# A change to a kernel

A Trainium2 kernel in raw Bass. Each change is traced through the code before it is run; then its result is given, and at the end why.

## The inputs

From the reference program:

~~~python
kernel_name = 'mk_adaln_ffn_d2_seqx_r8_e472f6'
~~~

The reference program's inputs, by name, type and shape:

~~~text
x: float32 [32, 128, 128]
cond_1024: float32 [32, 128]
L0_cond_gate_w: float32 [384, 4]
L0_cond_gate_b: float32 [4]
L0_cond_time_w: float32 [128, 8]
L0_cond_time_b: float32 [8]
L0_cond_ew1: float32 [4, 128, 512]
L0_cond_eb1: float32 [4, 512]
L0_cond_ew2: float32 [4, 512, 128]
L0_cond_eb2: float32 [4, 128]
L0_cond_sw1: float32 [128, 512]
L0_cond_sb1: float32 [512]
L0_cond_sw2: float32 [512, 128]
L0_cond_sb2: float32 [128]
L0_ffn_w_router: float32 [128, 8]
L0_ffn_w_gating: float32 [128, 8]
L0_ffn_w_gate: float32 [8, 128, 512]
L0_ffn_w_up: float32 [8, 128, 512]
L0_ffn_w_down: float32 [8, 512, 128]
L1_cond_W_router: float32 [8, 256]
L1_cond_router_bias: float32 [8]
L1_cond_s_w1: float32 [2, 256, 128]
L1_cond_s_w3: float32 [2, 256, 128]
L1_cond_s_w2: float32 [2, 128, 256]
L1_cond_r_w1: float32 [8, 128, 128]
L1_cond_r_w2: float32 [8, 128, 128]
L1_ffn_U1: float32 [128, 32]
L1_ffn_V1: float32 [32, 512]
L1_ffn_b1: float32 [512]
L1_ffn_U2: float32 [512, 32]
L1_ffn_V2: float32 [32, 128]
L1_ffn_b2: float32 [128]
~~~

## The kernel

This version passes the check below.

~~~python
from contextlib import ExitStack
import concourse.bass as bass
from concourse import mybir
ALU = mybir.AluOpType
ACT = mybir.ActivationFunctionType
F32 = mybir.dt.float32
F32R = mybir.dt.float32r
AX = mybir.AxisListType.X
P = 128
NB = 32
NT = NB * P
BLK = 512
NBLK = NT // BLK
SEG = (0, 42, 86, 128)
LAG = 5
NH = LAG + 1
NS = 4
NZ = 4
SM = {}
_at = 0
for _name, _n in [("gw", 12), ("tw", 8), ("wrx", 8), ("wrt", 8), ("rw", 16), ("gb", 4), ("tb", 8), ("rb", 8),
                  ("eb1", 16), ("sb1", 4), ("eb2", 4), ("sb2", 1), ("b1", 4), ("b2", 1), ("cond", 32),
                  ("tri8", 64), ("tri4", 16), ("m1", 1), ("m2", 1), ("ident", 128), ("ones", 128)]:
    SM[_name] = (_at, _at + _n)
    _at += _n
SMALL = _at
AW = 1024
BW = 1536
CW = 3584
FW = 1280
class Engine:
    def __init__(self, sem):
        self.sem, self.n, self.queue, self.seen = sem, 0, [], {}
    def wait(self, *marks):
        for m in marks:
            if m is not None and self.seen.get(id(m[0]), 0) < m[1]:
                self.seen[id(m[0])] = m[1]
                self.queue.append(lambda e, m=m: e.wait_ge(m[0], m[1]))
    def do(self, fn):
        self.n += 1
        self.queue.append(lambda e: fn(e).then_inc(self.sem, 1))
        return self.sem, self.n
    def go(self, fn):
        self.queue.append(fn)
    def last(self):
        return self.sem, self.n
    def run(self, e):
        for fn in self.queue:
            fn(e)
class Flow:
    def __init__(self, sem):
        self.sem, self.n = sem, 0
    def dma(self, eng, out, in_):
        self.n += 16
        eng.go(lambda e: e.dma_start(out, in_).then_inc(self.sem, 16))
        return self.sem, self.n
class Banks:
    def __init__(self, banks):
        self.banks, self.k, self.freed = banks, 0, [None] * len(banks)
    def take(self):
        i = self.k % len(self.banks)
        self.k += 1
        return i, self.banks[i]
class Item:
    def __init__(self, kind, blk, ex, f, last):
        self.kind, self.blk, self.ex, self.f, self.last = kind, blk, ex, f, last
        self.lo, self.hi = 0, P
        if kind == "A" and ex == 2:
            self.hi = SEG[2]
        if kind == "A" and ex == 3:
            self.lo = SEG[1]
        self.w = self.hi - self.lo
        self.n = 4 * self.w
def pause(n):
    for _ in range(n):
        yield
def plan():
    items = []
    for pair in range(0, NBLK, 2):
        for blk in (pair, pair + 1):
            items += [Item("A", blk, 0, f, f == 3) for f in range(4)]
        for blk in (pair, pair + 1):
            for ex in range(1, 5):
                items += [Item("A", blk, ex, f, f == 3) for f in range(4)]
    for ex in range(8):
        for blk in range(NBLK):
            items += [Item("B", blk, ex, f, f == 3) for f in range(4)]
    for blk in range(NBLK):
        items += [Item("S", blk, f // 2, f % 2, False) for f in range(4)]
        items += [Item("R", blk, e, 0, e == 7) for e in range(8)]
        if blk:
            items += [Item("F", blk - 1, 0, f, f == 3) for f in range(4)]
    items += [None] * (LAG + 4)
    items += [Item("F", NBLK - 1, 0, f, f == 3) for f in range(4)]
    return items
def build(nc, x_d, small_d, wa_d, wb_d, wc_d, wf_d, scr_d, out_d):
    with ExitStack() as ctx:
        def sb(name, shape, dt=F32, c=None):
            return (c or ctx).enter_context(nc.sbuf_tensor(name, shape, dt))
        def flow(name):
            return Flow(ctx.enter_context(nc.semaphore(name)))
        pe, act, dve, pool, sp = [Engine(ctx.enter_context(nc.semaphore("s_" + n)))
                                  for n in ("pe", "act", "dve", "pool", "sp")]
        XT = sb("XT", [P, NBLK, BLK])
        XH = sb("XH", [P, NBLK, BLK], F32R)
        XL = sb("XL", [P, NBLK, BLK], F32R)
        sm = sb("sm", [P, SMALL])
        WBH = sb("WBH", [P, 2, BW], F32R)
        WBL = sb("WBL", [P, 2, BW], F32R)
        ST = sb("ST", [P, 2, BW])
        CWB = sb("CWB", [P, 2, 4 * BLK])
        Sg = sb("Sg", [P, NS, BLK])
        Hf = sb("Hf", [P, NS, BLK])
        HH = sb("HH", [P, NH, BLK], F32R)
        HL = sb("HL", [P, NH, BLK], F32R)
        TMP = sb("TMP", [P, 2, BLK])
        CB = sb("CB", [P, 2, BLK])
        LR = sb("LR", [P, NB, 16])
        TP = sb("TP", [P, NB, 8])
        WG = sb("WG", [P, NB, 4])
        Gs = sb("Gs", [P, 3, NB])
        Gm = sb("Gm", [P, 3, NB])
        sc = sb("sc", [P, NB])
        q0 = sb("q0", [P, 1024])
        q1 = sb("q1", [P, 1024])
        q2 = sb("q2", [P, 256])
        q3 = sb("q3", [P, 256])
        q4 = sb("q4", [P, 128])
        r0 = sb("r0", [P, 32])
        r1 = sb("r1", [P, 32])
        r2 = sb("r2", [P, 32])
        actx = ctx.enter_context(ExitStack())
        WAH = sb("WAH", [P, 5, AW], F32R, actx)
        WAL = sb("WAL", [P, 5, AW], F32R, actx)
        actx.close()
        WCH = sb("WCH", [P, CW], F32R)
        WCL = sb("WCL", [P, CW], F32R)
        U1H = sb("U1H", [P, P], F32R)
        U1L = sb("U1L", [P, P], F32R)
        V1H = sb("V1H", [P, BLK], F32R)
        V1S = sb("V1S", [P, BLK], F32R)
        U2S = sb("U2S", [P, 4, 4, 32], F32R)
        V2H = sb("V2H", [P, P], F32R)
        V2L = sb("V2L", [P, P], F32R)
        PH = sb("PH", [P, BLK], F32R)
        PS = sb("PS", [P, BLK], F32R)
        QS = sb("QS", [P, BLK], F32R)
        ps = [ctx.enter_context(nc.psum_tensor(f"ps{i}", [P, BLK], F32)) for i in range(8)]
        zb = Banks(ps[0:NZ])
        ob = Banks(ps[NZ:NZ + 2])
        ab = Banks(ps[NZ + 2:8])
        fx = [flow(f"f_x{i}") for i in range(NBLK)]
        fsm = flow("f_sm")
        fst = [flow("f_st0"), flow("f_st1")]
        fwa = [flow(f"f_wa{i}") for i in range(6)]
        fscr = [flow(f"f_scr{i}") for i in range(4)]
        fcb = [flow(f"f_cb{i}") for i in range(8)]
        fout = flow("f_out")
        def S(name):
            return sm[:, SM[name][0]:SM[name][1]]
        def col(name, i=0):
            a = SM[name][0] + i
            return sm[:, a:a + 1]
        def mm(ps_, w, x, start, stop):
            pe.go(lambda e: e.matmul(ps_, w, x, start=start, stop=stop))
        def mm_last(ps_, w, x, start, stop):
            return pe.do(lambda e: e.matmul(ps_, w, x, start=start, stop=stop))
        def matmuls(out, pairs, start=True, stop=True):
            for k, (w, x) in enumerate(pairs):
                f = mm_last if k == len(pairs) - 1 else mm
                mark = f(out, w, x, start and k == 0, stop and k == len(pairs) - 1)
            return mark
        def split(eng_hi, eng_lo, src, hi, lo, ready, free):
            eng_hi.wait(*ready, *free)
            if eng_hi is act:
                h = act.do(lambda e: e.activation(hi, src, ACT.Copy))
            else:
                h = eng_hi.do(lambda e: e.tensor_copy(hi, src))
            eng_lo.wait(h, *ready, *free)
            low = eng_lo.do(lambda e: e.tensor_tensor(lo, src, hi.bitcast(F32), ALU.subtract))
            return h, low
        m_x = [None] * NBLK
        m_x[0] = fx[0].dma(sp, XT[:, 0, :], x_d[:, 0:BLK])
        stage_a = [ST[:, 0, 0:AW], ST[:, 1, 0:AW], CWB[:, 0, 0:AW], CWB[:, 0, AW:2 * AW], CWB[:, 1, 0:AW]]
        m_wa0 = [fwa[0].dma(sp, stage_a[0][:, 0:512], wa_d[:, 0:512])]
        m_sm = fsm.dma(sp, sm[:, :], small_d)
        m_wa0.append(fwa[1].dma(sp, stage_a[0][:, 512:AW], wa_d[:, 512:AW]))
        m_x[1] = fx[1].dma(sp, XT[:, 1, :], x_d[:, BLK:2 * BLK])
        m_wa = [None, fst[1].dma(sp, stage_a[1], wa_d[:, AW:2 * AW])]
        for b in range(2, NBLK):
            m_x[b] = fx[b].dma(sp, XT[:, b, :], x_d[:, b * BLK:(b + 1) * BLK])
        for i in range(2, 5):
            m_wa.append(fwa[i].dma(sp, stage_a[i], wa_d[:, i * AW:(i + 1) * AW]))
        act.wait(m_sm)
        m_sc = act.do(lambda e: e.activation(sc[:, :], S("cond"), ACT.Silu))
        m_split_x = [None] * NBLK
        m_split_x[0] = split(dve, dve, XT[:, 0, :], XH[:, 0, :], XL[:, 0, :], [m_x[0]], [])
        m_wA = [[None, None] for _ in range(5)]
        for h in range(2):
            c = slice(h * 512, h * 512 + 512)
            m_wA[0][h] = split(dve, dve if h == 0 else pool, stage_a[0][:, c], WAH[:, 0, c], WAL[:, 0, c],
                               [m_wa0[h]], [])
        m_split_x[1] = split(dve, pool, XT[:, 1, :], XH[:, 1, :], XL[:, 1, :], [m_x[1]], [])
        m_stage = [m_wA[0][0] + m_wA[0][1], None]
        def prep_a():
            for i in range(1, 5):
                for h in range(2):
                    c = slice(h * 512, h * 512 + 512)
                    m_wA[i][h] = split(act, pool, stage_a[i][:, c], WAH[:, i, c], WAL[:, i, c], [m_wa[i]], [])
                    yield
            m_stage[1] = m_wA[1][0] + m_wA[1][1]
            for g, r in ((0, (2, 3)), (1, (4,))):
                m_cwread[g] = [m for i in r for mm_ in m_wA[i] for m in mm_]
        def stage(slot, cols, src):
            assert m_stage[slot]
            sp.wait(*m_stage[slot])
            m_stage[slot] = None
            return fst[slot].dma(sp, ST[:, slot, 0:cols], src)
        def prep_x():
            for b in range(2, NBLK):
                m_split_x[b] = split(dve, pool, XT[:, b, :], XH[:, b, :], XL[:, b, :], [m_x[b]], [])
                yield from pause(4)
        m_wB = {}
        m_wC = {}
        last_up = {}
        last_down = {}
        m_cw = {}
        m_out = []
        m_acc = [None, None]
        m_tmp = [None, None]
        m_xt = [None] * NBLK
        m_feat = [list(m_split_x[b]) if m_split_x[b] else None for b in range(NBLK)]
        cbf = [None, None]
        m_cwread = {}
        m_g = [None]
        m_scr = {}
        free_sg = [None] * NS
        free_hf = [[] for _ in range(NS)]
        free_h = [None] * NH
        k_tmp = [0]
        def dv(fn, *marks):
            dve.wait(*marks, dve.last())
            return dve.do(fn)
        def bc(ap, axis, shape):
            return ap.unsqueeze(axis).to_broadcast(shape)
        def gates():
            xv = XT[:, :, :].rearrange("p k n -> p (k n)").rearrange("p (b t) -> p b t", t=P)
            for k in range(3):
                dve.wait(*m_x, m_sm)
                dve.do(lambda e, k=k: e.tensor_reduce(Gs[:, k, :], xv[:, :, SEG[k]:SEG[k + 1]], AX, ALU.add))
                if k < 2:
                    yield
            h_, p_, w_ = Gs[:, 0, :], Gs[:, 1, :], Gs[:, 2, :]
            dv(lambda e: e.tensor_tensor(r0[:, :], h_, p_, ALU.add))
            dv(lambda e: e.tensor_tensor(r1[:, :], w_, p_, ALU.add))
            dv(lambda e: e.tensor_tensor(r2[:, :], r0[:, :], w_, ALU.add))
            dv(lambda e: e.tensor_scalar(Gm[:, 0, :], r2[:, :], 1.0 / 128, None, ALU.mult))
            dv(lambda e: e.tensor_scalar(Gm[:, 1, :], r0[:, :], 1.0 / 86, None, ALU.mult))
            dv(lambda e: e.tensor_scalar(Gm[:, 2, :], r1[:, :], 1.0 / 86, None, ALU.mult))
            yield
            gp = q0[:, 0:384].rearrange("p (k b e) -> p k b e", k=3, e=4)
            gw = S("gw").rearrange("p (k e) -> p k e", k=3)
            for k in range(3):
                m_gp = dv(lambda e, k=k: e.tensor_tensor(gp[:, k, :, :], bc(Gm[:, k, :], 2, [P, NB, 4]),
                                                         bc(gw[:, k, :], 1, [P, NB, 4]), ALU.mult))
            mp = q0[:, 384:640].rearrange("p (b e) -> p b e", e=8)
            m_mp = dv(lambda e: e.tensor_tensor(mp, bc(sc[:, :], 2, [P, NB, 8]), bc(S("tw"), 1, [P, NB, 8]),
                                                ALU.mult), m_sc)
            tp = q0[:, 640:896].rearrange("p (b e) -> p b e", e=8)
            m_tp = dv(lambda e: e.tensor_tensor(tp, bc(S("cond"), 2, [P, NB, 8]), bc(S("wrt"), 1, [P, NB, 8]),
                                                ALU.mult))
            yield from pause(5)
            i, bk = ab.take()
            pe.wait(m_mp, ab.freed[i])
            matmuls(bk[:, 0:128], [(S("ones"), q0[:, k * 128:k * 128 + 128]) for k in range(3)])
            m_gl = matmuls(bk[:, 128:384], [(S("ones"), q0[:, 384:640])])
            j, bj = ab.take()
            pe.wait(m_tp, ab.freed[j])
            m_t = matmuls(bj[:, 0:256], [(S("ones"), q0[:, 640:896])])
            yield
            v4 = lambda a: a.rearrange("p (b e) -> p b e", e=4)
            t = v4(q2[:, 0:128])
            s = v4(q2[:, 128:256])
            mod = q3[:, 0:256].rearrange("p (b e) -> p b e", e=8)
            dv(lambda e: e.tensor_tensor(t, v4(bk[:, 0:128]), bc(S("gb"), 1, [P, NB, 4]), ALU.add), m_gl)
            ab.freed[i] = dv(lambda e: e.tensor_tensor(mod, bk[:, 128:384].rearrange("p (b e) -> p b e", e=8),
                                                       bc(S("tb"), 1, [P, NB, 8]), ALU.add))
            ab.freed[j] = dv(lambda e: e.tensor_copy(TP[:, :, :], bj[:, 0:256].rearrange(
                "p (b e) -> p b e", e=8)), m_t)
            dv(lambda e: e.scalar_tensor_tensor(out=s, in0=mod[:, :, 0:4], scalar=1.0, in1=t, op0=ALU.add,
                                                op1=ALU.mult))
            dv(lambda e: e.tensor_tensor(t, s, mod[:, :, 4:8], ALU.add))
            dv(lambda e: e.tensor_reduce(r0[:, :], t, AX, ALU.max))
            m = dv(lambda e: e.tensor_tensor(s, t, bc(r0[:, :], 2, [P, NB, 4]), ALU.subtract))
            act.wait(m)
            m = act.do(lambda e: e.activation(t, s, ACT.Exp))
            yield
            dv(lambda e: e.tensor_reduce(r0[:, :], t, AX, ALU.add), m)
            dv(lambda e: e.reciprocal(r1[:, :], r0[:, :]))
            dv(lambda e: e.tensor_tensor(s, t, bc(r1[:, :], 2, [P, NB, 4]), ALU.mult))
            yield
            rank(s, S("tri4"), NB, 4, v4(q3[:, 0:128]))
            dv(lambda e: e.scalar_tensor_tensor(out=t, in0=v4(q3[:, 0:128]), scalar=1.5, in1=s, op0=ALU.is_lt,
                                                op1=ALU.mult))
            yield
            dv(lambda e: e.tensor_reduce(r0[:, :], t, AX, ALU.add))
            dv(lambda e: e.tensor_scalar(r1[:, :], r0[:, :], 1e-8, None, ALU.add))
            dv(lambda e: e.reciprocal(r2[:, :], r1[:, :]))
            m_g[0] = dv(lambda e: e.tensor_tensor(WG[:, :, :], t, bc(r2[:, :], 2, [P, NB, 4]), ALU.mult))
        def rank(s, tri, nt, ne, out):
            n = nt * ne * ne
            shape = [P, nt, ne, ne]
            v = lambda a: a[:, 0:n].rearrange("p (t e j) -> p t e j", e=ne, j=ne)
            tv = tri.rearrange("p (e j) -> p e j", e=ne)
            sj, se = bc(s, 2, shape), bc(s, 3, shape)
            dv(lambda e: e.tensor_tensor(v(q0), sj, se, ALU.is_equal))
            dv(lambda e: e.tensor_tensor(q1[:, 0:n].rearrange("p (t k) -> p t k", t=nt),
                                         q0[:, 0:n].rearrange("p (t k) -> p t k", t=nt),
                                         bc(tri, 1, [P, nt, ne * ne]), ALU.mult))
            dv(lambda e: e.tensor_tensor(v(q0), sj, se, ALU.is_gt))
            dv(lambda e: e.tensor_tensor(q0[:, 0:n], q0[:, 0:n], q1[:, 0:n], ALU.add))
            dv(lambda e: e.tensor_reduce(out, v(q0), AX, ALU.add))
        def spread(layer, g, m_w):
            yield from pause(3)
            i, bk = ab.take()
            pe.wait(m_w, ab.freed[i])
            m = pe.do(lambda e: e.transpose(bk[:, 0:P], q4[:, :], S("ident")))
            yield
            m = ab.freed[i] = dv(lambda e: e.tensor_copy(q3[:, 0:P], bk[:, 0:P]), m)
            sp.wait(m)
            m_scr[layer, g] = fscr[2 * layer + g].dma(sp, scr_d[layer, g], q3[:, 0:P])
            m_q3[0] = m_scr[layer, g]
        m_q3 = [None]
        def load_cw(g, ex):
            sp.wait(m_scr[0, g], *m_cwread.get(g, []))
            src = scr_d[0, g].rearrange("(e t) k -> e (t k)", e=8)[ex].partition_broadcast(P)
            m_cw[g, ex] = fcb[g].dma(sp, CWB[:, g, :], src)
        def load_gate(blk, ex):
            sp.wait(m_scr[1, blk // 4], *m_cwread.get(("r", ex), []))
            src = scr_d[1, blk // 4].rearrange("(e t) k -> e (t k)", e=8)[ex][
                (blk % 4) * BLK:(blk % 4) * BLK + BLK].partition_broadcast(P)
            m_cw["r", blk, ex] = fcb[ex].dma(sp, CWB[:, ex // 4, (ex % 4) * BLK:(ex % 4) * BLK + BLK], src)
        def route0(g):
            v = LR[:, 16 * g:16 * g + 16, :].rearrange("p t (c e) -> p t c e", c=2)
            s4 = [P, 16, 2, 8]
            u = q2[:, 0:256].rearrange("p (t c e) -> p t c e", c=2, e=8)
            w = q3[:, 0:256].rearrange("p (t c e) -> p t c e", c=2, e=8)
            ra, rb = r0[:, 0:32].rearrange("p (t c) -> p t c", c=2), r1[:, 0:32].rearrange("p (t c) -> p t c", c=2)
            dv(lambda e: e.tensor_reduce(ra, v, AX, ALU.max))
            m = dv(lambda e: e.tensor_tensor(u, v, bc(ra, 3, s4), ALU.subtract))
            act.wait(m, m_q3[0])
            dve.wait(m_q3[0])
            act.do(lambda e: e.activation(w[:, :, 0, :], u[:, :, 0, :], ACT.Exp))
            m = act.do(lambda e: e.activation(w[:, :, 1, :], u[:, :, 1, :], ACT.Exp, scale=10.0))
            yield
            dv(lambda e: e.tensor_reduce(ra, w, AX, ALU.add), m)
            dv(lambda e: e.reciprocal(rb, ra))
            dv(lambda e: e.tensor_tensor(u, w, bc(rb, 3, s4), ALU.mult))
            yield
            c = q3[:, 0:128].rearrange("p (t e) -> p t e", e=8)
            dv(lambda e: e.tensor_tensor(c, u[:, :, 0, :], u[:, :, 1, :], ALU.mult))
            dv(lambda e: e.tensor_reduce(r0[:, 0:16], c, AX, ALU.add))
            dv(lambda e: e.tensor_scalar(r1[:, 0:16], r0[:, 0:16], 1e-9, None, ALU.add))
            dv(lambda e: e.reciprocal(r2[:, 0:16], r1[:, 0:16]))
            m = dv(lambda e: e.tensor_tensor(q4[:, :].rearrange("p (e t) -> p t e", e=8), c,
                                             bc(r2[:, 0:16], 2, [P, 16, 8]), ALU.mult))
            yield
            yield from spread(0, g, m)
            load_cw(g, 0)
        def route1(g):
            v = LR[:, 16 * g:16 * g + 16, 0:8]
            s3 = [P, 16, 8]
            s = q2[:, 0:128].rearrange("p (t e) -> p t e", e=8)
            sel = q2[:, 128:256].rearrange("p (t e) -> p t e", e=8)
            rk = q3[:, 0:128].rearrange("p (t e) -> p t e", e=8)
            a = q3[:, 128:256].rearrange("p (t e) -> p t e", e=8)
            act.wait(dve.last())
            m = act.do(lambda e: e.activation(s, v, ACT.Sigmoid))
            yield
            dv(lambda e: e.tensor_tensor(sel, s, bc(S("rb"), 1, s3), ALU.add), m, m_q3[0])
            rank(sel, S("tri8"), 16, 8, rk)
            yield
            dv(lambda e: e.tensor_scalar(rk, rk, 1.5, None, ALU.is_lt))
            dv(lambda e: e.tensor_tensor(sel, rk, s, ALU.mult))
            dv(lambda e: e.tensor_reduce(r0[:, 0:16], sel, AX, ALU.add))
            dv(lambda e: e.tensor_scalar(r1[:, 0:16], r0[:, 0:16], 1e-9, None, ALU.add))
            dv(lambda e: e.reciprocal(r2[:, 0:16], r1[:, 0:16]))
            dv(lambda e: e.tensor_scalar(r0[:, 0:16], r0[:, 0:16], 1e-9, None, ALU.is_gt))
            yield
            dv(lambda e: e.tensor_tensor(r1[:, 0:16], r0[:, 0:16], r2[:, 0:16], ALU.mult))
            dv(lambda e: e.tensor_scalar(r2[:, 0:16], r0[:, 0:16], -0.5, 0.5, ALU.mult, ALU.add))
            dv(lambda e: e.tensor_tensor(a, s, bc(r1[:, 0:16], 2, s3), ALU.mult))
            dv(lambda e: e.tensor_tensor(s, a, bc(r2[:, 0:16], 2, s3), ALU.add))
            m = dv(lambda e: e.tensor_tensor(q4[:, :].rearrange("p (e t) -> p t e", e=8), s, rk, ALU.mult))
            yield
            yield from spread(1, g, m)
        def prep_b(ex):
            slot = ex % 2
            m = stage(slot, BW, wb_d[ex])
            m_wB[ex] = [None] * 3
            for k in range(3):
                yield
                c = slice(k * 512, k * 512 + 512)
                m_wB[ex][k] = split(dve, pool, ST[:, slot, c], WBH[:, slot, c], WBL[:, slot, c], [m],
                                    [last_down.get(("B", ex - 2))])
            m_stage[slot] = m_wB[ex][2]
        def prep_c():
            free = [last_down["A"]]
            for k in range(2):
                m = stage(k, 768, wc_d[:, k * 768:k * 768 + 768])
                pool.wait(m)
                m2 = pool.do(lambda e, k=k: e.tensor_scalar(ST[:, k, 512:768], ST[:, k, 512:768], 0.5, None,
                                                            ALU.mult))
                yield
                for c0, c1 in ((0, 512), (512, 768)):
                    mk = split(dve, pool, ST[:, k, c0:c1], WCH[:, k * 768 + c0:k * 768 + c1],
                               WCL[:, k * 768 + c0:k * 768 + c1], [m, m2], free)
                    yield
                m_stage[k] = mk
            for k in range(2):
                m = stage(k, 1024, wc_d[:, 1536 + k * 1024:2560 + k * 1024])
                for h in range(2):
                    a = 1536 + k * 1024 + h * 512
                    mk = split(dve, pool, ST[:, k, h * 512:h * 512 + 512], WCH[:, a:a + 512],
                               WCL[:, a:a + 512], [m], free)
                    yield
                m_stage[k] = mk
            m = stage(0, FW, wf_d)
            mk = split(dve, pool, ST[:, 0, 0:128], U1H[:, :], U1L[:, :], [m], free)
            yield
            dve.wait(m, *free)
            m1 = dve.do(lambda e: e.tensor_copy(V1H[:, :], ST[:, 0, 128:640]))
            dve.wait(m, m1, *free)
            m1 = dve.do(lambda e: e.scalar_tensor_tensor(
                out=V1S[:, :], in0=V1H[:, :].bitcast(F32), scalar=col("m2"), in1=ST[:, 0, 128:640], op0=ALU.mult,
                op1=ALU.add))
            yield
            u2 = ST[:, 0, 640:1152].rearrange("p (f r c) -> p f r c", f=4, r=4)
            pool.wait(m, *free)
            for r in (0, 2):
                mu = pool.do(lambda e, r=r: e.tensor_copy(U2S[:, :, r, :], u2[:, :, r, :]))
            pool.wait(mu)
            for r in (1, 3):
                mu = pool.do(lambda e, r=r: e.tensor_tensor(U2S[:, :, r, :], u2[:, :, r, :],
                                                            U2S[:, :, r - 1, :].bitcast(F32), ALU.subtract))
            yield
            mv = split(dve, pool, ST[:, 0, 1152:1280], V2H[:, :], V2L[:, :], [m], free)
            m_stage[0] = [m1, mu, *mv]
            m_wC["all"] = [mv[1], m1]
        def xs(it):
            if it.w == P:
                return XH[:, it.blk, :], XL[:, it.blk, :]
            return [t[:, it.blk, :].rearrange("p (b t) -> p b t", t=P)[:, :, it.lo:it.hi] for t in (XH, XL)]
        def three(wh, wl, xh, xl):
            return [(wh, xh), (wh, xl), (wl, xh)]
        def first(it, out, wcols, ready):
            wh, wl = wcols
            i, bk = zb.take()
            pe.wait(*ready, zb.freed[i])
            o = bk[:, 0:it.n]
            if it.w != P:
                o = o.rearrange("p (b t) -> p b t", t=it.w)
            xh, xl = xs(it)
            out.append((i, bk, matmuls(o, three(wh, wl, xh, xl))))
        def up(it):
            it.z = []
            if it.kind == "A":
                a = it.f * P
                first(it, it.z, (WAH[:, it.ex, a:a + P], WAL[:, it.ex, a:a + P]),
                      [*m_wA[it.ex][0], *m_feat[it.blk]])
            elif it.kind == "B":
                for k in range(2):
                    a = k * 512 + it.f * P
                    s = it.ex % 2
                    first(it, it.z, (WBH[:, s, a:a + P], WBL[:, s, a:a + P]),
                          [*m_wB[it.ex][k], *m_feat[it.blk]])
            elif it.kind == "S":
                for k in range(2):
                    a = it.ex * 768 + k * 256 + it.f * P
                    first(it, it.z, (WCH[:, a:a + P], WCL[:, a:a + P]), [*m_wC["all"], *m_feat[it.blk]])
            elif it.kind == "R":
                a = 1536 + it.ex * 256
                first(it, it.z, (WCH[:, a:a + P], WCL[:, a:a + P]), m_feat[it.blk])
            else:
                i, bk = zb.take()
                assert m_pblk[0] == it.blk
                pe.wait(m_p[0], zb.freed[i])
                it.z.append((i, bk, matmuls(bk[:, :], [(V1S[:, it.f * P:it.f * P + P], PS[:, :])])))
            if it.kind == "F":
                m_ps[0] = pe.last()
            else:
                last_up[it.blk] = pe.last()
        n_read = [0] * 8
        def middle(it, k):
            s, n = k % NS, it.n
            i, bk, m_z = it.z[0]
            f_hf = free_hf[s]
            if it.kind in ("A", "F"):
                fn = ACT.Gelu_apprx_tanh
                if it.kind == "F":
                    bias = col("b1", it.f)
                elif it.ex == 0:
                    bias = col("sb1", it.f)
                else:
                    bias = col("eb1", 4 * (it.ex - 1) + it.f)
                act.wait(m_z, m_sm, *f_hf)
                it.h = zb.freed[i] = act.do(lambda e: e.activation(Hf[:, s, 0:n], bk[:, 0:n], fn, bias=bias))
                return
            act.wait(m_z, free_sg[s])
            fn = ACT.Gelu if it.kind == "R" else ACT.Silu
            m = zb.freed[i] = act.do(lambda e: e.activation(Sg[:, s, :], bk[:, :], fn))
            if it.kind == "R":
                q = CWB[:, it.ex // 4, (it.ex % 4) * BLK:(it.ex % 4) * BLK + BLK]
                pool.wait(m, m_cw["r", it.blk, it.ex], *f_hf)
                it.h = pool.do(lambda e: e.tensor_tensor(Hf[:, s, :], Sg[:, s, :], q, ALU.mult))
                m_cwread["r", it.ex] = [it.h]
                n_read[it.ex] += 1
            else:
                j, bj, m_u = it.z[1]
                dve.wait(m, m_u, *f_hf)
                it.h = zb.freed[j] = dve.do(lambda e: e.tensor_tensor(Hf[:, s, :], bj[:, :], Sg[:, s, :], ALU.mult))
            free_sg[s] = it.h
        def parts(it, k):
            s, hs, n = k % NS, k % NH, it.n
            on_act = it.kind in ("B", "S", "F") or (it.kind == "A" and k % 2) or (it.kind == "R" and k % 2)
            it.parts = split(act if on_act else dve, dve, Hf[:, s, 0:n], HH[:, hs, 0:n], HL[:, hs, 0:n],
                             [it.h], [free_h[hs]])
            free_hf[s] = list(it.parts)
        unit = {}
        def down(it, k):
            hs, n = k % NH, it.n
            if it.kind == "A":
                a = 512 + it.f * P
                key, w, ready = "A", (WAH[:, it.ex, a:a + P], WAL[:, it.ex, a:a + P]), m_wA[it.ex][1]
            elif it.kind == "B":
                a = 1024 + it.f * P
                key, w, ready = "B", (WBH[:, it.ex % 2, a:a + P], WBL[:, it.ex % 2, a:a + P]), m_wB[it.ex][2]
            elif it.kind == "F":
                key, w, ready = "F", None, []
            else:
                a = it.ex * 768 + 512 + it.f * P if it.kind == "S" else 1536 + it.ex * 256 + P
                key, w, ready = "C", (WCH[:, a:a + P], WCL[:, a:a + P]), []
            new = key not in unit
            if new:
                r = ab if key == "F" else ob
                unit[key] = (r,) + r.take()
                pe.wait(unit[key][0].freed[unit[key][1]])
            r, i, bk = unit[key]
            pe.wait(*it.parts, *ready)
            if key == "F":
                u = U2S[:, it.f, :, :].rearrange("p r c -> p (r c)")
                pairs = [(u, HH[:, hs, :]), (u, HL[:, hs, :])]
            else:
                pairs = three(*w, HH[:, hs, 0:n], HL[:, hs, 0:n])
            m = free_h[hs] = matmuls(bk[:, 0:n], pairs, start=new, stop=it.last)
            if it.kind == "A":
                last_down["A"] = m
            if it.kind == "B":
                last_down["B", it.ex] = m
            if it.last:
                del unit[key]
                it.o = (r, i, bk, m)
                return True
        def finish(it):
            r, i, bk, m = it.o
            c = it.blk % 2
            t = k_tmp[0] % 2
            n, w = it.n, it.w
            if it.kind == "A":
                if it.ex == 0:
                    dve.wait(m, m_sm, *(cbf[c] or []))
                    m_acc[c] = r.freed[i] = dve.do(lambda e: e.tensor_scalar(CB[:, c, :], bk[:, :], col("sb2"), None,
                                                                             ALU.add))
                    return
                ex = it.ex - 1
                k_tmp[0] += 1
                dve.wait(m, m_g[0], m_tmp[t])
                wg = WG[:, 4 * it.blk:4 * it.blk + 4, ex:ex + 1].to_broadcast([P, 4, w])
                v = lambda a: a[:, 0:n].rearrange("p (b t) -> p b t", t=w)
                md = r.freed[i] = dve.do(lambda e: e.scalar_tensor_tensor(
                    out=v(TMP[:, t, :]), in0=v(bk), scalar=col("eb2", ex), in1=wg, op0=ALU.add, op1=ALU.mult))
                acc = CB[:, c, :].rearrange("p (b t) -> p b t", t=P)[:, :, it.lo:it.hi]
                pool.wait(md, m_acc[c])
                m_acc[c] = m_tmp[t] = pool.do(lambda e: e.tensor_tensor(acc, acc, v(TMP[:, t, :]), ALU.add))
                if it.ex == 4:
                    gens.append(close_a(it.blk))
            elif it.kind == "B":
                k_tmp[0] += 1
                g = it.blk // 4
                q = CWB[:, g, (it.blk % 4) * BLK:(it.blk % 4) * BLK + BLK]
                dve.wait(m, m_cw[g, it.ex], m_tmp[t])
                md = r.freed[i] = dve.do(lambda e: e.tensor_tensor(TMP[:, t, :], bk[:, :], q, ALU.mult))
                m_cwread[g] = [md]
                if it.blk % 4 == 3:
                    if it.ex < 7:
                        load_cw(g, it.ex + 1)
                    else:
                        for e in range(4 * g, 4 * g + 4):
                            m_cwread["r", e] = [md]
                xt = XT[:, it.blk, :]
                pool.wait(md, m_xt[it.blk])
                m_tmp[t] = m_xt[it.blk] = pool.do(lambda e: e.tensor_tensor(xt, xt, TMP[:, t, :], ALU.add))
                if it.ex == 7:
                    gens.append(close_b(it.blk))
            elif it.kind == "R":
                gens.append(close_c(it))
            else:
                gens.append(close_f(it))
        def close_a(blk):
            c = blk % 2
            m = m_acc[c]
            yield from pause(2)
            parts_ = split(act, dve, CB[:, c, :], XH[:, blk, :], XL[:, blk, :], [m], [last_up[blk]])
            m_feat[blk] = list(parts_)
            yield
            i, bk = ab.take()
            pe.wait(m, m_sm, ab.freed[i])
            for t in range(4):
                mk = matmuls(bk[:, t * 16:t * 16 + 16], [(CB[:, c, t * P:t * P + P], S("rw"))])
            cbf[c] = [*parts_, mk]
            yield
            dve.wait(mk)
            ab.freed[i] = dve.do(lambda e: e.tensor_copy(LR[:, 4 * blk:4 * blk + 4, :],
                                                         bk[:, 0:64].rearrange("p (t e) -> p t e", e=16)))
            if blk % 4 == 3:
                yield
                yield from route0(blk // 4)
        def close_b(blk):
            yield
            parts_ = split(act, dve, XT[:, blk, :], XH[:, blk, :], XL[:, blk, :], [m_xt[blk]], [last_up[blk]])
            m_feat[blk] = list(parts_)
            yield
            i, bk = ab.take()
            pe.wait(m_xt[blk], ab.freed[i])
            for t in range(4):
                mk = matmuls(bk[:, t * 8:t * 8 + 8], [(XT[:, blk, t * P:t * P + P], S("wrx"))])
            yield
            dve.wait(mk)
            ab.freed[i] = dve.do(lambda e: e.tensor_tensor(
                LR[:, 4 * blk:4 * blk + 4, 0:8], bk[:, 0:32].rearrange("p (t e) -> p t e", e=8),
                TP[:, 4 * blk:4 * blk + 4, :], ALU.add))
            if blk % 4 == 3:
                yield
                yield from route1(blk // 4)
        next_gate = [0] * 8
        def load_gates():
            for e, b in enumerate(next_gate):
                if b < NBLK and (1, b // 4) in m_scr and ("r", e) in m_cwread and n_read[e] == b:
                    load_gate(b, e)
                    next_gate[e] += 1
        m_p = [None]
        m_ph = [None]
        m_pblk = [None]
        m_ps = [None]
        m_qs = [None]
        def close_c(it):
            r, i, bk, m = it.o
            blk = it.blk
            t = k_tmp[0] % 2
            k_tmp[0] += 1
            act.wait(m, m_tmp[t])
            mt = r.freed[i] = act.do(lambda e: e.activation(TMP[:, t, :], bk[:, :], ACT.Copy, scale=0.25))
            parts_ = split(dve, dve, TMP[:, t, :], XH[:, blk, :], XL[:, blk, :], [mt], [last_up[blk]])
            m_tmp[t] = parts_[1]
            yield from pause(3)
            j, bj = zb.take()
            pe.wait(*parts_, *m_wC["all"], zb.freed[j])
            m = matmuls(bj[:, :], three(U1H[:, :], U1L[:, :], XH[:, blk, :], XL[:, blk, :]))
            last_up[blk] = m
            act.wait(m, m_ph[0])
            mh = act.do(lambda e: e.activation(PH[:, :], bj[:, :], ACT.Copy))
            dve.wait(mh, m, m_ps[0])
            m_p[0] = zb.freed[j] = dve.do(lambda e: e.scalar_tensor_tensor(
                out=PS[:, :], in0=PH[:, :].bitcast(F32), scalar=col("m1"), in1=bj[:, :], op0=ALU.mult, op1=ALU.add))
            m_ph[0] = m_p[0]
            m_pblk[0] = blk
        def close_f(it):
            r, i, bk, m = it.o
            blk = it.blk
            act.wait(m, m_ph[0])
            mh = act.do(lambda e: e.activation(PH[:, :], bk[:, :], ACT.Copy))
            dve.wait(mh, m, m_qs[0])
            mq = r.freed[i] = m_ph[0] = dve.do(lambda e: e.scalar_tensor_tensor(
                out=QS[:, :], in0=PH[:, :].bitcast(F32), scalar=col("m2"), in1=bk[:, :], op0=ALU.mult, op1=ALU.add))
            yield from pause(3)
            j, bj = zb.take()
            pe.wait(mq, zb.freed[j])
            m = matmuls(bj[:, :], [(V2H[:, :], QS[:, :]), (V2L[:, :], QS[:, :])])
            m_qs[0] = m
            yield
            c = blk % 2
            dve.wait(m, *(cbf[c] or []))
            my = zb.freed[j] = dve.do(lambda e: e.scalar_tensor_tensor(
                out=CB[:, c, :], in0=bj[:, :], scalar=col("b2"), in1=XT[:, blk, :], op0=ALU.add, op1=ALU.add))
            sp.wait(my)
            cbf[c] = [fout_b[blk].dma(sp, out_d[:, blk * BLK:blk * BLK + BLK], CB[:, c, :])]
            m_out.append(cbf[c][0])
        fout_b = [flow(f"f_o{i}") for i in range(NBLK)]
        items = plan()
        first_slot = {}
        for k, it in enumerate(items):
            if it is None:
                continue
            first_slot.setdefault((it.kind, it.ex), k)
            first_slot.setdefault(("blk", it.kind, it.blk), k)
        gens = []
        starts = {0: [prep_a()], 4: [gates()], 12: [prep_x()], first_slot["blk", "A", 5]: [prep_b(0)],
                  first_slot["B", 1] + LAG + 12: [prep_c()]}
        for ex in range(1, 8):
            starts.setdefault(first_slot["B", ex - 1] + (LAG + 3 if ex > 1 else LAG + 2 + 14), []).append(prep_b(ex))
        n = len(items)
        for k in range(n + LAG + 20):
            load_gates()
            gens += starts.get(k, [])
            live = []
            for g in gens[:]:
                try:
                    next(g)
                    live.append(g)
                except StopIteration:
                    pass
            gens[:] = live
            for b in range(NBLK):
                if m_feat[b] is None and m_split_x[b]:
                    m_feat[b] = list(m_split_x[b])
            if k < n and items[k]:
                up(items[k])
                middle(items[k], k)
            if 1 <= k <= n and items[k - 1]:
                parts(items[k - 1], k - 1)
            if LAG <= k < n + LAG and items[k - LAG]:
                it = items[k - LAG]
                if down(it, k - LAG):
                    finish(it)
        assert not gens and len(m_out) == NBLK
        sp.wait(*m_out, *m_scr.values())
        block = ctx.enter_context(nc.Block())
        @block.sync
        def _(e):
            sp.run(e)
        @block.tensor
        def _(e):
            pe.run(e)
        @block.scalar
        def _(e):
            act.run(e)
        @block.vector
        def _(e):
            dve.run(e)
        @block.gpsimd
        def _(e):
            pool.run(e)
def kernel(**inputs):
    import numpy as np
    import concourse.bacc as bacc
    from concourse.bass_utils import run_bass_kernel_spmd
    a = {k: np.asarray(v) for k, v in inputs.items()}
    f32 = np.float32
    perm = np.r_[0:42, 84:128, 42:84]
    def rows(w):
        return w.reshape(-1, P, w.shape[-1]).transpose(1, 0, 2).reshape(P, -1)
    def cols(v):
        return v.reshape(-1, P).T
    def every(v):
        return np.broadcast_to(v.reshape(1, -1), (P, v.size))
    x = a["x"][:, perm, :].reshape(NT, P).T
    part = np.arange(P)[:, None] // 32
    wr = a["L1_cond_W_router"]
    small = {
        "gw": rows(a["L0_cond_gate_w"]), "tw": a["L0_cond_time_w"], "wrx": wr[:, :P].T, "wrt": wr[:, P:].T,
        "rw": np.concatenate([a["L0_ffn_w_router"], a["L0_ffn_w_gating"]], 1),
        "gb": every(a["L0_cond_gate_b"]), "tb": every(a["L0_cond_time_b"]), "rb": every(a["L1_cond_router_bias"]),
        "eb1": cols(a["L0_cond_eb1"]), "sb1": cols(a["L0_cond_sb1"]), "eb2": cols(a["L0_cond_eb2"]),
        "sb2": cols(a["L0_cond_sb2"]), "b1": cols(a["L1_ffn_b1"]), "b2": cols(a["L1_ffn_b2"]),
        "cond": a["cond_1024"].T,
        "tri8": every(np.tril(np.ones((8, 8), f32), -1)), "tri4": every(np.tril(np.ones((4, 4), f32), -1)),
        "m1": -(part % 2).astype(f32), "m2": -(part // 2).astype(f32),
        "ident": np.eye(P, dtype=f32), "ones": np.ones((P, P), f32),
    }
    small = np.concatenate([small[n] for n in SM], 1)
    wa = [a["L0_cond_sw1"], rows(a["L0_cond_sw2"])]
    for e in range(4):
        wa += [a["L0_cond_ew1"][e], rows(a["L0_cond_ew2"][e])]
    wb = np.stack([np.concatenate([a["L0_ffn_w_gate"][e], a["L0_ffn_w_up"][e], rows(a["L0_ffn_w_down"][e])], 1)
                   for e in range(8)])
    wc = []
    for e in range(2):
        wc += [a["L1_cond_s_w1"][e].T, a["L1_cond_s_w3"][e].T, rows(a["L1_cond_s_w2"][e].T)]
    for e in range(8):
        wc += [a["L1_cond_r_w1"][e].T, a["L1_cond_r_w2"][e].T]
    u2 = rows(np.tile(a["L1_ffn_U2"], (1, 4)))
    wf = [np.tile(a["L1_ffn_U1"], (1, 4)), np.tile(a["L1_ffn_V1"], (4, 1)), u2, np.tile(a["L1_ffn_V2"], (4, 1))]
    nc = bacc.Bacc("TRN2", target_bir_lowering=False, num_devices=1)
    arrays, args = {}, []
    for name, v in [("x", x), ("small", small), ("wa", np.concatenate(wa, 1)), ("wb", wb),
                    ("wc", np.concatenate(wc, 1)), ("wf", np.concatenate(wf, 1))]:
        v = np.ascontiguousarray(v)
        arrays[f"in_{name}_dram"] = v
        args.append(nc.dram_tensor(f"in_{name}_dram", v.shape, mybir.dt.from_np(v.dtype), kind="ExternalInput").ap())
    args.append(nc.dram_tensor("scratch", (2, 2, P, P), F32, kind="Internal").ap())
    args.append(nc.dram_tensor("out_0_dram", (P, NT), F32, kind="ExternalOutput").ap())
    build(nc, *args)
    r = run_bass_kernel_spmd(nc, [arrays], core_ids=[0])
    y = r.results[0]["out_0_dram"].T.reshape(NB, P, P)
    back = np.argsort(perm)
    return np.ascontiguousarray(y[:, back, :])
~~~

## The check

Each version is built for the chip and then run in the instruction-level simulator with its race detector on. The run must end, and the outputs must be finite and agree with the reference within bounds. A version can fail by a data race, a semaphore race, a deadlock, NaN or inf, wrong values, a read of memory that it has not written, or a refusal by the build. The simulator fills memory that was never written with NaN and refuses most reads of bytes that still belong to an earlier tile.

## Change 1, to the kernel above

~~~diff
--- before.py
+++ after.py
@@ -15,6 +15,7 @@
 LAG = 5
 NH = LAG + 1
 NS = 4
+NG = 3
 NZ = 4
 SM = {}
 _at = 0
@@ -85,13 +86,17 @@
     for ex in range(8):
         for blk in range(NBLK):
             items += [Item("B", blk, ex, f, f == 3) for f in range(4)]
-    for blk in range(NBLK):
-        items += [Item("S", blk, f // 2, f % 2, False) for f in range(4)]
-        items += [Item("R", blk, e, 0, e == 7) for e in range(8)]
-        if blk:
-            items += [Item("F", blk - 1, 0, f, f == 3) for f in range(4)]
-    items += [None] * (LAG + 4)
-    items += [Item("F", NBLK - 1, 0, f, f == 3) for f in range(4)]
+    def shared(blk):
+        return [Item("S", blk, f // 2, f % 2, False) for f in range(4)]
+    def routed(blk):
+        return [Item("R", blk, e, 0, e == 7) for e in range(8)]
+    def final(blk):
+        return [Item("F", blk, 0, f, f == 3) for f in range(4)]
+    for b in range(0, NBLK, 2):
+        items += shared(b) + shared(b + 1) + routed(b) + routed(b + 1)
+        if b:
+            items += final(b - 2) + final(b - 1)
+    items += [None] * 2 + final(NBLK - 2) + [None] * (LAG + 4) + final(NBLK - 1)
     return items
 def build(nc, x_d, small_d, wa_d, wb_d, wc_d, wf_d, scr_d, out_d):
     with ExitStack() as ctx:
@@ -109,7 +114,7 @@
         WBL = sb("WBL", [P, 2, BW], F32R)
         ST = sb("ST", [P, 2, BW])
         CWB = sb("CWB", [P, 2, 4 * BLK])
-        Sg = sb("Sg", [P, NS, BLK])
+        Sg = sb("Sg", [P, NG, BLK])
         Hf = sb("Hf", [P, NS, BLK])
         HH = sb("HH", [P, NH, BLK], F32R)
         HL = sb("HL", [P, NH, BLK], F32R)
@@ -143,7 +148,7 @@
         V2H = sb("V2H", [P, P], F32R)
         V2L = sb("V2L", [P, P], F32R)
         PH = sb("PH", [P, BLK], F32R)
-        PS = sb("PS", [P, BLK], F32R)
+        PS = sb("PS", [P, 2, BLK], F32R)
         QS = sb("QS", [P, BLK], F32R)
         ps = [ctx.enter_context(nc.psum_tensor(f"ps{i}", [P, BLK], F32)) for i in range(8)]
         zb = Banks(ps[0:NZ])
@@ -234,7 +239,7 @@
         m_cwread = {}
         m_g = [None]
         m_scr = {}
-        free_sg = [None] * NS
+        free_sg = [None] * NG
         free_hf = [[] for _ in range(NS)]
         free_h = [None] * NH
         k_tmp = [0]
@@ -299,7 +304,7 @@
             dv(lambda e: e.reciprocal(r1[:, :], r0[:, :]))
             dv(lambda e: e.tensor_tensor(s, t, bc(r1[:, :], 2, [P, NB, 4]), ALU.mult))
             yield
-            rank(s, S("tri4"), NB, 4, v4(q3[:, 0:128]))
+            yield from rank(s, S("tri4"), NB, 4, v4(q3[:, 0:128]))
             dv(lambda e: e.scalar_tensor_tensor(out=t, in0=v4(q3[:, 0:128]), scalar=1.5, in1=s, op0=ALU.is_lt,
                                                 op1=ALU.mult))
             yield
@@ -311,14 +316,17 @@
             n = nt * ne * ne
             shape = [P, nt, ne, ne]
             v = lambda a: a[:, 0:n].rearrange("p (t e j) -> p t e j", e=ne, j=ne)
-            tv = tri.rearrange("p (e j) -> p e j", e=ne)
             sj, se = bc(s, 2, shape), bc(s, 3, shape)
             dv(lambda e: e.tensor_tensor(v(q0), sj, se, ALU.is_equal))
+            yield
             dv(lambda e: e.tensor_tensor(q1[:, 0:n].rearrange("p (t k) -> p t k", t=nt),
                                          q0[:, 0:n].rearrange("p (t k) -> p t k", t=nt),
                                          bc(tri, 1, [P, nt, ne * ne]), ALU.mult))
+            yield
             dv(lambda e: e.tensor_tensor(v(q0), sj, se, ALU.is_gt))
+            yield
             dv(lambda e: e.tensor_tensor(q0[:, 0:n], q0[:, 0:n], q1[:, 0:n], ALU.add))
+            yield
             dv(lambda e: e.tensor_reduce(out, v(q0), AX, ALU.add))
         def spread(layer, g, m_w):
             yield from pause(3)
@@ -352,14 +360,16 @@
             dve.wait(m_q3[0])
             act.do(lambda e: e.activation(w[:, :, 0, :], u[:, :, 0, :], ACT.Exp))
             m = act.do(lambda e: e.activation(w[:, :, 1, :], u[:, :, 1, :], ACT.Exp, scale=10.0))
-            yield
+            yield from pause(2)
             dv(lambda e: e.tensor_reduce(ra, w, AX, ALU.add), m)
             dv(lambda e: e.reciprocal(rb, ra))
+            yield
             dv(lambda e: e.tensor_tensor(u, w, bc(rb, 3, s4), ALU.mult))
             yield
             c = q3[:, 0:128].rearrange("p (t e) -> p t e", e=8)
             dv(lambda e: e.tensor_tensor(c, u[:, :, 0, :], u[:, :, 1, :], ALU.mult))
             dv(lambda e: e.tensor_reduce(r0[:, 0:16], c, AX, ALU.add))
+            yield
             dv(lambda e: e.tensor_scalar(r1[:, 0:16], r0[:, 0:16], 1e-9, None, ALU.add))
             dv(lambda e: e.reciprocal(r2[:, 0:16], r1[:, 0:16]))
             m = dv(lambda e: e.tensor_tensor(q4[:, :].rearrange("p (e t) -> p t e", e=8), c,
@@ -376,14 +386,15 @@
             a = q3[:, 128:256].rearrange("p (t e) -> p t e", e=8)
             act.wait(dve.last())
             m = act.do(lambda e: e.activation(s, v, ACT.Sigmoid))
-            yield
+            yield from pause(2)
             dv(lambda e: e.tensor_tensor(sel, s, bc(S("rb"), 1, s3), ALU.add), m, m_q3[0])
-            rank(sel, S("tri8"), 16, 8, rk)
+            yield from rank(sel, S("tri8"), 16, 8, rk)
             yield
             dv(lambda e: e.tensor_scalar(rk, rk, 1.5, None, ALU.is_lt))
             dv(lambda e: e.tensor_tensor(sel, rk, s, ALU.mult))
             dv(lambda e: e.tensor_reduce(r0[:, 0:16], sel, AX, ALU.add))
             dv(lambda e: e.tensor_scalar(r1[:, 0:16], r0[:, 0:16], 1e-9, None, ALU.add))
+            yield
             dv(lambda e: e.reciprocal(r2[:, 0:16], r1[:, 0:16]))
             dv(lambda e: e.tensor_scalar(r0[:, 0:16], r0[:, 0:16], 1e-9, None, ALU.is_gt))
             yield
@@ -483,16 +494,15 @@
                 first(it, it.z, (WCH[:, a:a + P], WCL[:, a:a + P]), m_feat[it.blk])
             else:
                 i, bk = zb.take()
-                assert m_pblk[0] == it.blk
-                pe.wait(m_p[0], zb.freed[i])
-                it.z.append((i, bk, matmuls(bk[:, :], [(V1S[:, it.f * P:it.f * P + P], PS[:, :])])))
+                pe.wait(m_p[it.blk], zb.freed[i])
+                it.z.append((i, bk, matmuls(bk[:, :], [(V1S[:, it.f * P:it.f * P + P], PS[:, it.blk % 2, :])])))
             if it.kind == "F":
-                m_ps[0] = pe.last()
+                m_ps[it.blk] = pe.last()
             else:
                 last_up[it.blk] = pe.last()
         n_read = [0] * 8
         def middle(it, k):
-            s, n = k % NS, it.n
+            s, g, n = k % NS, k % NG, it.n
             i, bk, m_z = it.z[0]
             f_hf = free_hf[s]
             if it.kind in ("A", "F"):
@@ -506,20 +516,20 @@
                 act.wait(m_z, m_sm, *f_hf)
                 it.h = zb.freed[i] = act.do(lambda e: e.activation(Hf[:, s, 0:n], bk[:, 0:n], fn, bias=bias))
                 return
-            act.wait(m_z, free_sg[s])
+            act.wait(m_z, free_sg[g])
             fn = ACT.Gelu if it.kind == "R" else ACT.Silu
-            m = zb.freed[i] = act.do(lambda e: e.activation(Sg[:, s, :], bk[:, :], fn))
+            m = zb.freed[i] = act.do(lambda e: e.activation(Sg[:, g, :], bk[:, :], fn))
             if it.kind == "R":
                 q = CWB[:, it.ex // 4, (it.ex % 4) * BLK:(it.ex % 4) * BLK + BLK]
                 pool.wait(m, m_cw["r", it.blk, it.ex], *f_hf)
-                it.h = pool.do(lambda e: e.tensor_tensor(Hf[:, s, :], Sg[:, s, :], q, ALU.mult))
+                it.h = pool.do(lambda e: e.tensor_tensor(Hf[:, s, :], Sg[:, g, :], q, ALU.mult))
                 m_cwread["r", it.ex] = [it.h]
                 n_read[it.ex] += 1
             else:
                 j, bj, m_u = it.z[1]
                 dve.wait(m, m_u, *f_hf)
-                it.h = zb.freed[j] = dve.do(lambda e: e.tensor_tensor(Hf[:, s, :], bj[:, :], Sg[:, s, :], ALU.mult))
-            free_sg[s] = it.h
+                it.h = zb.freed[j] = dve.do(lambda e: e.tensor_tensor(Hf[:, s, :], bj[:, :], Sg[:, g, :], ALU.mult))
+            free_sg[g] = it.h
         def parts(it, k):
             s, hs, n = k % NS, k % NH, it.n
             on_act = it.kind in ("B", "S", "F") or (it.kind == "A" and k % 2) or (it.kind == "R" and k % 2)
@@ -540,6 +550,8 @@
             else:
                 a = it.ex * 768 + 512 + it.f * P if it.kind == "S" else 1536 + it.ex * 256 + P
                 key, w, ready = "C", (WCH[:, a:a + P], WCL[:, a:a + P]), []
+            if key == "C":
+                key = ("C", it.blk)
             new = key not in unit
             if new:
                 r = ab if key == "F" else ob
@@ -648,10 +660,9 @@
                 if b < NBLK and (1, b // 4) in m_scr and ("r", e) in m_cwread and n_read[e] == b:
                     load_gate(b, e)
                     next_gate[e] += 1
-        m_p = [None]
+        m_p = {}
         m_ph = [None]
-        m_pblk = [None]
-        m_ps = [None]
+        m_ps = {}
         m_qs = [None]
         def close_c(it):
             r, i, bk, m = it.o
@@ -669,11 +680,10 @@
             last_up[blk] = m
             act.wait(m, m_ph[0])
             mh = act.do(lambda e: e.activation(PH[:, :], bj[:, :], ACT.Copy))
-            dve.wait(mh, m, m_ps[0])
-            m_p[0] = zb.freed[j] = dve.do(lambda e: e.scalar_tensor_tensor(
-                out=PS[:, :], in0=PH[:, :].bitcast(F32), scalar=col("m1"), in1=bj[:, :], op0=ALU.mult, op1=ALU.add))
-            m_ph[0] = m_p[0]
-            m_pblk[0] = blk
+            dve.wait(mh, m, m_ps.get(blk - 2))
+            m_p[blk] = zb.freed[j] = dve.do(lambda e: e.scalar_tensor_tensor(
+                out=PS[:, blk % 2, :], in0=PH[:, :].bitcast(F32), scalar=col("m1"), in1=bj[:, :], op0=ALU.mult, op1=ALU.add))
+            m_ph[0] = m_p[blk]
         def close_f(it):
             r, i, bk, m = it.o
             blk = it.blk
~~~

### Trace

1. The diff, in order.
- `NG = 3` is added, and `Sg` shrinks from 4 slots to 3.
- `plan()`: the last phase goes by pairs of blocks, `shared(b) + shared(b + 1) + routed(b) + routed(b + 1)`, then `final(b - 2) + final(b - 1)`. At the end come 2 `None`, `final(6)`, 9 `None`, `final(7)`.
- `PS` becomes `[P, 2, BLK]`, 2 KiB more per partition, the same amount that `Sg` gives back.
- `free_sg` has `NG` entries, indexed by `k % NG`.
- `rank` becomes a generator with four yields. It is called with `yield from` in `gates` and `route1`, and the unused `tv` goes.
- `route0` and `route1` get more yields.
- `up`, kind F: the assert on `m_pblk` goes, `m_p` and `m_ps` are keyed by block, and `PS[:, it.blk % 2, :]` is read.
- `down`: key C becomes `("C", blk)`, so two accumulators in `ob` can be open.
- `close_c` writes `PS[:, blk % 2, :]` after `m_ps.get(blk - 2)`.

2. `Sg`. Within item k, ACT writes slot `k % 3` after `free_sg[g]`, and the reader's mark is stored by `free_sg[g] = it.h` in the same `middle` call. Item k+3 finds it (an A or F item leaves the slot's older mark in place, which stays correct). This closes. SBUF size is unchanged: minus 2048 plus 2048 bytes.

3. Two open C units. A takes 8*5 = 40 banks from `ob` and B takes 64, so C0 gets ps4 and C1 gets ps5. They are separate banks, so one group's start cannot clear the other's bits; the Trainium skill's PSUM page limits that clear to one bank. C2 takes ps4 after `close_c(0)` has set `r.freed[i]`. C3 takes ps5 four items later than C2, after `close_c(1)` has run its first step. This closes.

4. The `rank` yields in `gates`. Who writes `WG`, and is the mark present when `finish` asks? Generators run before `up` and `down` in each trip. `gates` starts at trip 4.
- Trip 4: reduce k=0. Trip 5: k=1. Trip 6: k=2 and the means, then a yield.
- Trip 7: products, then `pause(5)`, with yields at 7, 8, 9, 10, 11.
- Trip 12: matmuls. Trip 13: up to `ACT.Exp`. Trip 14: normalisation, then a yield.
- Before the change: trip 15 runs the whole rank and the `is_lt`; trip 16 writes `WG` and sets `m_g[0]`.
- After the change: trip 15 is_equal, 16 mult, 17 is_gt, 18 add, 19 reduce and `is_lt` with a yield, 20 `m_g[0] = dv(... WG[:, :, :] ...)`.

5. The first reader of `WG`. Items 0-3 are A ex 0 of block 0, 4-7 ex 0 of block 1, and 8-11 ex 1 of block 0. Item 11 has `last` and goes through `down` at trip 11 + LAG = 16. `finish` then queues `dve.wait(m, m_g[0], m_tmp[t])` and the `scalar_tensor_tensor` with `in1=wg`, where `wg = WG[:, 4 * it.blk:4 * it.blk + 4, ex:ex + 1]`.
- Before the change, generators at trip 16 had already queued the `WG` write, so the margin was zero trips.
- Now `m_g[0]` is still `None` at trip 16. `Engine.wait` skips `None`, so nothing is awaited.

6. Could the write still come first on the chip? Both instructions sit on the DVE queue. The read is queued at trip 16, the write at trip 20, and the write's `dv` also waits on `dve.last()`, a later mark than the read. So on every schedule the read precedes the write. No other line writes `WG`: it appears only in the `sb` allocation, in the last `dv` of `gates` and in `finish`. The 4-block slice for `ex` 0 of block 0 is memory never written, which the simulator holds as NaN. The product goes to `TMP`, and Pool adds it into `CB[:, 0, :]`. The next user, item 15 (ex 2), finishes at trip 20 after the generators, so only this first unit is hit.

7. Remaining: `PS`. Count positions from the start of the pair b = 2: shared 0-7, routed(2) 8-15, routed(3) 16-23, final(0) 24-27, final(1) 28-31. The last R of block 2 is at 15, its `down` at 20; `close_c(2)` has its first step at 21, `pause(3)` yields at 21, 22, 23, and it continues at 24, before `up` of final(0) f=0 in that trip. `m_ps.get(0)` is therefore `None`. DVE overwrites `PS[:, 0, :]` with block 2 after waiting only for `mh`, `m` and nothing from F. PE's F(0) f=0 waits on `m_p[0]`, which is old, and on the freed mark of another z bank. The read and the write are unordered. For f=3 the z ring has come round to the bank of `close_c(2)`, whose `freed` is `m_p[2]`, so that read takes block 2's data for certain. This is a second fault: a data race and wrong values.

8. The other parity: `close_c(3)` reaches its write at trip 32, after final(1) at 28-31, so `m_ps[1]` exists. That one closes. At the end `m_p[6]` and `m_p[7]` exist before final(6) at 34 and final(7) at 47.

9. Gates of routing. With q the last item of B ex 7 block 3, its `finish` is at q+5 and `close_b` starts at q+6. Counting the yields of `close_b` (4), `route1` (2 + 4 + 4) and `spread` (3 + 1), `m_scr[1, 0]` is set on the 19th step, at q+24. `load_gates` at q+25 precedes `up` of R(0,0), which is at q+17+8 = q+25. The key exists, with no trip to spare. `route1(1)` first touches the scratch at q+26, after `route1(0)` ended at q+24. This closes.

10. Weighing. Two faults stand. The `WG` read of step 5 comes near the start of the run and happens on every schedule, by queue order on one engine. The `PS` conflict of step 7 comes in the last phase. The forecast is that the run stops first over the read of `WG` bytes that were never written; their NaN content makes E the near neighbour of this finding, and B follows later.

Verdict before the run: it reads memory that it has not written, or goes out of bounds (chance of passing: 2 in 100).

### Result

The version read memory that it had not written, or went out of bounds.

~~~text
RuntimeError: Attempt to read data for sbuf tensor WG (id: 22) accessed memory that's uninitialized
~~~

## Trying a fix

Steps 4 to 6 found this: `WG` in the message is read at trip 16 with `m_g[0]` still `None`; its write comes at trip 20. Shortening `pause(5)` by four keeps the `rank` yields. Step 7's `PS` overwrite needs `close_c` to pause four trips longer.

~~~diff
--- before.py
+++ after.py
@@ -275,5 +275,5 @@
             m_tp = dv(lambda e: e.tensor_tensor(tp, bc(S("cond"), 2, [P, NB, 8]), bc(S("wrt"), 1, [P, NB, 8]),
                                                 ALU.mult))
-            yield from pause(5)
+            yield from pause(1)
             i, bk = ab.take()
             pe.wait(m_mp, ab.freed[i])
@@ -674,5 +674,5 @@
             parts_ = split(dve, dve, TMP[:, t, :], XH[:, blk, :], XL[:, blk, :], [mt], [last_up[blk]])
             m_tmp[t] = parts_[1]
-            yield from pause(3)
+            yield from pause(7)
             j, bj = zb.take()
             pe.wait(*parts_, *m_wC["all"], zb.freed[j])
~~~

`WG` is queued at trip 16, before `down` of item 11. `close_c(2)` reaches its write at position 28, after final(0) at 24-27 has set `m_ps[0]`; `close_c(3)` moves to 36, after final(1). `m_p[6]` at 28 and `m_p[7]` at 36 still precede final(6) at 34 and final(7) at 47. SBUF is unchanged. The new risk is `close_c(3)` and `close_f(0)` taking z banks in one trip, but four banks suffice. A pass is likely. Chance of passing: 90 in 100.

The patched version passed the check.

The run confirms that `WG` is now written before its first read; it was not run on a chip. The patch cures that fault. The `pause(7)` hunk was not tested alone, so only the recount shows that it was needed. The patch gives up four trips of spacing before the matmuls in `gates` and delays each `PS` write by four trips. Both margins stay thin: `Engine.wait` still skips a missing mark, and `m_ps.get(blk - 2)` can still return one.

## Why change 1 failed

The deciding rule is in the code: each engine's queue follows build order, and a mark still `None` when the wait is built means no wait, by `if m is not None`. Before the change the generators, which run ahead of `down` within a trip, had stored `m_g[0]` in the very trip of its first reader, with no trip to spare.

The same rule governs `PS`: a slot's overwrite waits for the slot's earlier reader only if that reader has already been built.

A chip would be harmed too (not run): block 0's first routed expert would be weighted by whatever bytes SBUF held.

The trace in hindsight. Steps 4 to 6 decided it, with the right cause. Nothing rested on left-out lines.

The failing result settles the `WG` read only. The second fault, in step 7, was never reported by a run, since the failing run stopped on `WG`. Recounted, it holds: `close_c(2)` writes `PS[:, 0, :]` at position 24 of its pair, before `up` of final(0) stores `m_ps[0]`.

The patched version does not have it: final(0) stays at 24-27, and `close_c(2)` writes at 15 + 5 + 1 + 7 = 28, with `m_ps[0]` present. Its pass agrees with that recount.

To carry over. When yields are added to a generator that queues instructions, or the order of the items changes, recount the trip at which each mark is stored against the trip at which the first instruction that needs it is queued, especially where the wait helper silently skips `None`.
